# A change to a kernel

A Trainium2 kernel in raw Bass. Each change is traced through the code before it is run; then its result is given, and at the end why.

## The inputs

From the reference program:

~~~python
kernel_name = 'mk_decoder_postln_d2_seqx_r8_f33d34'
~~~

The reference program's inputs, by name, type and shape:

~~~text
x: float32 [128, 64, 128]
ctx_1024: float32 [128, 64, 128]
pos_BxS2: int32 [128, 64]
mask_Bx1xSxS2_ff1: float32 [128, 1, 64, 64]
L0_attn_input_norm_w: float32 [128]
L0_attn_ffn_norm_w: float32 [128]
L0_attn_in_proj_W: float32 [128, 512]
L0_attn_conv_W: float32 [4, 1, 256]
L0_attn_conv_b: float32 [256]
L0_attn_dt_W: float32 [256, 256]
L0_attn_dt_b: float32 [256]
L0_attn_B_W: float32 [256, 64]
L0_attn_C_W: float32 [256, 64]
L0_attn_A_log: float32 [64]
L0_attn_out_proj_W: float32 [256, 128]
L0_attn_gate_W: float32 [128, 256]
L0_attn_up_W: float32 [128, 256]
L0_attn_down_W: float32 [256, 128]
L0_xattn_w_q: float32 [128, 128]
L0_xattn_b_q: float32 [128]
L0_xattn_w_k: float32 [128, 128]
L0_xattn_b_k: float32 [128]
L0_xattn_w_v: float32 [128, 128]
L0_xattn_b_v: float32 [128]
L0_xattn_w_o: float32 [128, 128]
L0_xattn_b_o: float32 [128]
L0_ffn_norm1_w: float32 [128]
L0_ffn_norm2_w: float32 [128]
L0_ffn_wq: float32 [128, 128]
L0_ffn_wk: float32 [128, 128]
L0_ffn_wv: float32 [128, 128]
L0_ffn_wo: float32 [128, 128]
L0_ffn_router_w: float32 [128, 8]
L0_ffn_sh_gate: float32 [128, 256]
L0_ffn_sh_up: float32 [128, 256]
L0_ffn_sh_down: float32 [256, 128]
L0_ffn_e_gate: float32 [8, 128, 256]
L0_ffn_e_up: float32 [8, 128, 256]
L0_ffn_e_down: float32 [8, 256, 128]
L1_attn_Wq: float32 [128, 1024]
L1_attn_Wk: float32 [128, 256]
L1_attn_Wv: float32 [128, 256]
L1_attn_Wo: float32 [1024, 128]
L1_xattn_wq_w: float32 [128, 128]
L1_xattn_wq_b: float32 [128]
L1_xattn_wk_w: float32 [128, 128]
L1_xattn_wk_b: float32 [128]
L1_xattn_wv_w: float32 [128, 128]
L1_xattn_wv_b: float32 [128]
L1_xattn_wo_w: float32 [128, 128]
L1_xattn_wo_b: float32 [128]
L1_ffn_in_proj_w: float32 [4, 384, 128]
L1_ffn_in_proj_b: float32 [4, 384]
L1_ffn_out_proj_w: float32 [4, 128, 128]
L1_ffn_out_proj_b: float32 [4, 128]
L1_ffn_ln1_w: float32 [4, 128]
L1_ffn_ln1_b: float32 [4, 128]
L1_ffn_lin1_w: float32 [4, 512, 128]
L1_ffn_lin1_b: float32 [4, 512]
L1_ffn_lin2_w: float32 [4, 128, 512]
L1_ffn_lin2_b: float32 [4, 128]
L1_ffn_ln2_w: float32 [4, 128]
L1_ffn_ln2_b: float32 [4, 128]
L1_ffn_gate_w: float32 [4, 128]
L1_ffn_gate_b: float32 [4]
~~~

## The kernel

This version passes the check below. Parts that the changes do not touch are left out, as marked.

~~~python
from contextlib import ExitStack
import numpy as np
import concourse.bass as bass
from concourse import mybir
F32 = mybir.dt.float32
BF16 = mybir.dt.bfloat16
I32 = mybir.dt.int32
ACT = mybir.ActivationFunctionType
ALU = mybir.AluOpType
AX = mybir.AxisListType
B, S, D = 128, 64, 128
TILES = B * S // 128
# ... lines 13 to 16 left out
    def __init__(self, sem, per, unit=1):
        self.sem, self.per, self.unit = sem, per, unit
    def at(self, i, k=None):
        v = i * (self.per * self.unit) + ((self.per if k is None else k) * self.unit + 1)
        return max(v, 1) if isinstance(v, int) else v
# ... lines 22 to 26 left out
    def at(self, i, u):
        v = (i - u) * (16 // len(self.sems) * self.per) + (16 * self.per + 1)
        return max(v, 1) if isinstance(v, int) else v
# ... lines 30 to 42 left out
        sem = self.nc.alloc_semaphore(name=f"{self.name}_{name}")
# ... lines 44 to 46 left out
    def counter(self, name, per=1):
        return Signal(self.semaphore(name), per)
# ... lines 49 to 66 left out
def attention8(nc, sems, ps, name, x_in, x_out, w, ctx=None, pre_norm=False, qkv_bias=False, rope=None,
# ... lines 68 to 72 left out
    with ExitStack() as mem:
        st = Stage(nc, sems, mem, name)
        ident = st.sb("ident", [128, 128])
# ... lines 76 to 101 left out
        loads = [(ident[:], w["ident"]), (head_mask[:], w["head_mask"])]
# ... lines 103 to 215 left out
        with nc.Block() as block:
# ... lines 217 to 302 left out
            def _(pe):
                def turn(i, u):
# ... lines 305 to 317 left out
                    for t in range(2):
                        mm = nc.tensor.transpose(lead_ps[:, 128 * t:128 * t + 128], src[:, t, :], ident[:])
                    if has_ctx:
                        for t in range(2):
                            mm = nc.tensor.transpose(lead_ps[:, 256 + 128 * t:384 + 128 * t], c[:, u, t, :], ident[:])
# ... lines 323 to 350 left out
                def scores(i, u):
# ... lines 352 to 365 left out
                    for b in range(4):
                        t, b2 = b // 2, b % 2
                        for g in range(4):
                            rows = slice(32 * g, 32 * g + 32)
# ... lines 370 to 374 left out
                def turn_p(i, u, t):
                    pe.wait_ge(p_ready.sem, p_ready.at(i))
                    pe.wait_ge(pT_ready.sem, pT_ready.at(i, t))
                    for g in range(4):
                        for jj in range(2):
                            c0 = 128 * (2 * g + jj)
                            mm = nc.tensor.transpose(
                                ps[:, 6 + c0 // 512, c0 % 512:c0 % 512 + 128],
                                P_g[:, u, g, t, 2 * jj:2 * jj + 2, :].rearrange("p h k -> p (h k)"), ident[:])
# ... lines 384 to 432 left out
            def _(act):
# ... lines 434 to 468 left out
                def lay_values(i, u):
                    act.wait_ge(v_done.sem, v_done.at(i))
                    act.wait_ge(o_done.sem, o_done.at(i - 2))
                    for h2 in range(2):
                        part = slice(64 * h2, 64 * h2 + 64)
# ... lines 474 to 739 left out
def mamba(nc, sems, ps, dram, x_in, x_out):
    CHUNKS, T, E, N = TILES // 4, 64, 256, 64
    RING = 4
# ... lines 743 to 750 left out
    with ExitStack() as mem:
        st = Stage(nc, sems, mem, "mb")
        ident = st.sb("ident", [128, 128])
# ... lines 754 to 786 left out
        dA = st.sb("dA", [128, RING, 1024])
        m = st.sb("m", [128, RING, 1024])
# ... lines 789 to 805 left out
        pieces_loaded = st.slot_signal("pieces_loaded", PIECE_DMAS)
        set_pool = st.counter("set_pool", 2)
        zeroed = st.counter("zeroed", 3)
        passed = st.counter("passed")
        sp_passed = st.counter("sp_passed")
        set_act = st.counter("set_act", 3)
        set_dve = st.counter("set_dve", 5)
        normed = st.counter("normed", 4)
        nrstd_ready = st.counter("nrstd_ready", 2)
        scaled = st.counter("scaled")
        xT_done = st.counter("xT_done")
        xT_ready = st.counter("xT_ready", 2)
        conv_done = st.counter("conv_done", 2)
        conv_taken = st.counter("conv_taken", 2)
        gates_done = st.counter("gates_done", 2)
        gates_taken = st.counter("gates_taken", 2)
        tanh_x = st.counter("tanh_x", 2)
        tanh_z = st.counter("tanh_z", 2)
        x_scaled = st.counter("x_scaled", 2)
        z_scaled = st.counter("z_scaled", 2)
        x_ready = st.counter("x_ready", 2)
        z_ready = st.counter("z_ready", 2)
        c_proj = st.counter("c_proj")
        cn_ready = st.counter("cn_ready")
        dtp_done = st.counter("dtp_done", 2)
        dtp_taken = st.counter("dtp_taken", 2)
        lp_step = st.counter("lp_step", len(STEPS))
        ut_done = st.counter("ut_done")
        ut_taken = st.counter("ut_taken")
        bc_done = st.counter("bc_done")
        bc_taken = st.counter("bc_taken")
        own_ready = st.counter("own_ready")
        cb_step = st.counter("cb_step")
        cb_ready = st.counter("cb_ready")
        cbu_ready = st.counter("cbu_ready")
        hi_ready = st.counter("hi_ready")
        mid_ready = st.counter("mid_ready")
        rest_ready = st.counter("rest_ready")
        lo_ready = st.counter("lo_ready")
        cz_ready = st.counter("cz_ready", 2)
# ... lines 846 to 855 stand in the diff
        yz_ready = st.counter("yz_ready")
        yzT_done = st.counter("yzT_done")
# ... lines 858 to 865 stand in the diff
        def xc(u, f, j):
            return xz[:, u, 512 * f + 128 * j:512 * f + 128 * j + 128]
        def zs(u, j):
            return xz[:, u, 1024 + 256 * j:1024 + 256 * j + 256]
        def before(sig, i, t, parts=1):
            if t > RING:
                return sig.at(i, parts * (t - RING))
            return sig.at(i - 1, parts * (60 + t if t < RING else 60))
        def loop(eng, chunk, first, last):
            first()
            chunk(0, 0, 3, False)
            with looped(nc, eng, 0, (CHUNKS - 4) // 4) as r:
                for v in range(4):
                    chunk(4 * r + (1 + v), (1 + v) % 2, 3, True)
            for i in range(CHUNKS - 3, CHUNKS):
                chunk(i, i % 2, CHUNKS - 1 - i, True)
            last()
        st.begin()
        with nc.Block() as block:
            @block.sync
            def _(sp):
                def load_x(i):
                    sp.wait_ge(scaled.sem, scaled.at(i - 1))
                    sp.sem_inc(sp_passed.sem, 1)
                    rows = x_rows[bass.ds(512 * i, 512)].rearrange("(b j l) d -> j b l d", b=8, j=4)
                    for j in range(4):
                        sp.dma_start(x[:, j], rows[j]).then_inc(x_loaded.sem, 16)
                def load_res(i, j):
                    sp.wait_ge(y_ready.sem, y_ready.at(4 * i + j - 2))
                    sp.sem_inc(sp_passed.sem, 1)
                    rows = x_rows[bass.ds(512 * i, 512)].rearrange("(b j l) d -> j b l d", b=8, j=4)
                    sp.dma_start(x_res[:, j % 2], rows[j]).then_inc(res_loaded.of(j % 2), 16)
                def spread_pieces(i, j):
                    k, s = 4 * i + j, j % 2
                    sp.wait_ge(lo_ready.sem, lo_ready.at(k))
                    sp.sem_inc(sp_passed.sem, 1)
                    if j >= 2:
                        sp.wait_ge(dt_done.sem, dt_done.at(i, 16 * (j - 2) + 15))
                        sp.sem_inc(sp_passed.sem, 1)
                        sp.wait_ge(ub_done.sem, ub_done.at(i, 16 * (j - 2) + 16))
                        sp.sem_inc(sp_passed.sem, 1)
                    else:
                        sp.wait_ge(dt_done.sem, dt_done.at(i - 1, 16 * (j + 2) + 15))
                        sp.sem_inc(sp_passed.sem, 1)
                        sp.wait_ge(ub_done.sem, ub_done.at(i - 1, min(16 * (j + 2) + 16, T - 1)))
# ... lines 911 to 921 left out
                def first():
                    load_x(0)
                    sp.dma_start(ident[:], dram["ident"]).then_inc(ident_loaded.sem, 16)
# ... lines 925 to 936 left out
                    if lead >= 3:
                        load_x(i + 3)
                    load_res(i, 1)
                    spread_pieces(i, 2)
                    store(i, 0)
                    load_res(i, 2)
                    spread_pieces(i, 3)
                    store(i, 1)
                    load_res(i, 3)
                    if lead:
                        spread_pieces(i + 1, 0)
                    store(i, 2)
                def last():
                    store(CHUNKS - 1, 3)
                    for s in range(2):
                        sp.wait_ge(y_stored.of(s), y_stored.at(4 * CHUNKS - 2 + s, s))
                loop(sp, chunk, first, last)
            @block.tensor
            def _(pe):
                def by_quarters(out, weights, moving, start, stop, grouped=True):
                    for c in range(0, 128, 32):
                        mm = nc.tensor.matmul(out[c:c + 32], weights[:, c:c + 32], moving, start=start, stop=stop,
                                              skip_group_check=not grouped)
                    return mm
                def pieces_here(i, j):
                    pe.wait_ge(pieces_loaded.of(j % 2), pieces_loaded.at(4 * i + j, j % 2))
                def products(dt, ub, v):
                    if dt:
                        i, t = dt
                        pe.wait_ge(dA_ready.sem, dA_ready.at(i, t - 1))
                        if t == 1 or t % 16 == 0:
                            pieces_here(i, t // 16)
                        for pl in range(2):
                            for g in range(2):
                                k = slice(64 * g, 64 * g + 64)
                                mm = nc.tensor.matmul(ps[:, DT + g, 256 * pl:256 * pl + 256], sel[k, pl],
                                                      ur[k, t // 16 % 2, t % 16], start=True, stop=True)
                        mm.then_inc(dt_done.sem, 1)
                    if ub:
# ... lines 976 to 984 stand in the diff
                            for g in range(2):
                                k = slice(64 * g, 64 * g + 64)
                                mm = nc.tensor.matmul(ps[:, UB + 2 * ((t + v) % 2) + g, 256 * pl:256 * pl + 256],
# ... lines 988 to 1003 stand in the diff
                                              stop=tl == 15)
                    mm.then_inc(y_summed.sem, 1)
                def turn(i):
                    pe.wait_ge(scaled.sem, scaled.at(i))
                    for j in range(4):
                        mm = nc.tensor.transpose(ps[:, PJ, 128 * j:128 * j + 128], xn[:, j], ident[:])
                    mm.then_inc(xT_done.sem, 1)
                def conv_tap(i, f, n):
                    half, k = n // 4, n % 4
                    if n == 0:
                        pe.wait_ge(xT_ready.sem, xT_ready.at(i))
                    cols, rows = slice(256 * half, 256 * half + 256), slice(4 * half, 4 * half + 4)
                    mm = by_quarters(ps[:, PJ, cols], w_conv[:, k, 128 * f:128 * f + 128], xT[:, rows, k:k + 64],
                                     k == 0, k == 3)
                    if n == 7:
                        mm.then_inc(conv_done.sem, 1)
                def gates(i, j):
                    if j == 2:
                        pe.wait_ge(gates_taken.sem, gates_taken.at(i, 1))
                    n = j % 2
                    mm = by_quarters(ps[:, PJ, 256 * n:256 * n + 256], xT_tok[:, j],
                                     w_in[:, 2:4].rearrange("p m e -> p (m e)"), True, True)
                    if n == 1:
                        mm.then_inc(gates_done.sem, 1)
                def project_dt(i, u, e, n):
                    half, f = n // 2, n % 2
                    if e == 0 and half == 0:
                        pe.wait_ge(x_ready.sem, x_ready.at(i, f + 1))
                    if e == 1 and n == 0:
                        pe.wait_ge(dtp_taken.sem, dtp_taken.at(i, 1))
                    mm = by_quarters(ps[:, PJ, 256 * half:256 * half + 256], w_dt[:, f, 128 * e:128 * e + 128],
                                     xz[:, u, 512 * f + 256 * half:512 * f + 256 * half + 256], f == 0, f == 1)
                    if n == 3:
                        mm.then_inc(dtp_done.sem, 1)
                def project_c(i, u, n):
                    half, f = n // 2, n % 2
                    if n == 0:
                        pe.wait_ge(x_ready.sem, x_ready.at(i))
                    mm = by_quarters(ps[:, PJ, 256 * half:256 * half + 256], w_c2[:, f],
# ... lines 1043 to 1045 left out
                def turn_u(i, j):
                    pe.wait_ge(lp_step.sem, lp_step.at(i))
                    for v in range(2):
                        for f in range(2):
                            mm = nc.tensor.transpose(ps[:, PJ, E * v + 128 * f:E * v + 128 * f + 128],
                                                     du[:, 1 - v, 512 * f + 128 * j:512 * f + 128 * j + 128], ident[:])
                    mm.then_inc(ut_done.sem, 1)
                def project_bc(i, u, j):
                    pe.wait_ge(ut_taken.sem, ut_taken.at(4 * i + j))
                    for f in range(2):
                        mm = by_quarters(ps[:, PJ, 0:2 * N], xc(u, f, j), w_bc[:, f], f == 0, f == 1)
                    mm.then_inc(bc_done.sem, 1)
                def turn_y(i, u, j):
                    pe.wait_ge(yz_ready.sem, yz_ready.at(4 * i + j))
                    for f in range(2):
                        mm = nc.tensor.transpose(ps[:, PJ, 128 * f:128 * f + 128], ys[:, 128 * f:128 * f + 128], ident[:])
                    mm.then_inc(yzT_done.sem, 1)
                def project_out(i, j):
                    pe.wait_ge(yzT_ready.sem, yzT_ready.at(4 * i + j))
                    for f in range(2):
                        mm = by_quarters(ps[:, PJ, 0:128], yzT[:, f], w_out[:, f], f == 0, f == 1)
# ... lines 1067 to 1132 left out
                        if j == 0:
                            turn_y(i - 1, 1 - u, 3)
                        else:
                            turn_y(i, u, j - 1)
                    if tl == 6 and behind:
                        if j == 0:
                            project_out(i - 1, 3)
                        else:
                            project_out(i, j - 1)
                    if tl == 8:
                        if behind:
                            pe.wait_ge(y_ready.sem, y_ready.at(k - 1))
                        else:
                            pe.wait_ge(bc_taken.sem, bc_taken.at(k + 2))
                    if j == 0:
                        if lead >= 2:
                            if tl == 8:
                                turn(i + 2)
                            elif tl == 10:
                                pe.wait_ge(xT_ready.sem, xT_ready.at(i + 2))
                            if tl in (10, 11, 12, 13):
                                gates(i + 2, tl - 10)
                        if lead and tl == 14:
                            if lead >= 2:
                                pe.wait_ge(gates_taken.sem, gates_taken.at(i + 2))
                            project_c(i + 1, 1 - u, 0)
                            project_c(i + 1, 1 - u, 1)
                        if lead and tl == 15:
                            project_c(i + 1, 1 - u, 2)
                    elif j == 1:
                        if lead and tl == 0:
                            project_c(i + 1, 1 - u, 3)
                        if lead >= 2 and tl >= 8:
                            conv_tap(i + 2, 0, tl - 8)
                    elif lead >= 2 and tl >= 8:
                        if j == 2:
                            conv_tap(i + 2, 1, tl - 8)
                        else:
                            project_dt(i + 2, u, (tl - 8) // 4, (tl - 8) % 4)
# ... lines 1172 to 1182 stand in the diff
                            products(dt, (i, t + 1) if t else None, u)
                        else:
                            products(dt, (i + 1, t + 2 - T) if lead else None, 1 - u)
                def last():
                    contract(CHUNKS - 1, T - 1)
                    pe.wait_ge(y_ready.sem, y_ready.at(4 * CHUNKS - 2))
                    turn_y(CHUNKS - 1, (CHUNKS - 1) % 2, 3)
                    project_out(CHUNKS - 1, 3)
                loop(pe, chunk, first, last)
            @block.scalar
# ... lines 1193 to 1199 stand in the diff
                    act.wait_ge(x_loaded.sem, x_loaded.at(i))
                    act.wait_ge(nrstd_ready.sem, nrstd_ready.at(i - 1, 1))
                    act.wait_ge(xT_done.sem, xT_done.at(i - 1))
                    nc.scalar.activation(xn[:, j], x[:, j], ACT.Square, accum_out=msq[:, j:j + 1]).then_inc(
                        normed.sem, 1)
                def take_turn(i):
                    act.wait_ge(xT_done.sem, xT_done.at(i))
                    act.wait_ge(conv_done.sem, conv_done.at(i - 1))
                    act.wait_ge(gates_done.sem, gates_done.at(i - 1))
                    nc.scalar.activation(xT_tok[:].rearrange("p j t -> p (j t)"), ps[:, PJ, :], ACT.Identity,
                                         scale=norm_w[:, 0:1]).then_inc(xT_ready.sem, 1)
                    nc.scalar.activation(xT[:, :, 1:65].rearrange("p b (j l) -> p j b l", j=4),
                                         ps[:, PJ, :].rearrange("p (j b l) -> p j b l", j=4, b=8), ACT.Identity,
                                         scale=norm_w[:, 0:1]).then_inc(xT_ready.sem, 1)
                def take_conv(i, f):
                    act.wait_ge(conv_done.sem, conv_done.at(i, f + 1))
                    act.wait_ge(x_ready.sem, x_ready.at(i - 1, f + 1))
                    nc.scalar.activation(raw[:, 512 * f:512 * f + 512].rearrange("p (j b l) -> p b j l", j=4, b=8),
                                         ps[:, PJ, :].rearrange("p (b j l) -> p b j l", b=8, j=4), ACT.Identity,
                                         bias=conv_b[:, f:f + 1], scale=0.5).then_inc(conv_taken.sem, 1)
                def take_gates(i, half):
                    act.wait_ge(gates_done.sem, gates_done.at(i, half + 1))
                    act.wait_ge(z_ready.sem, z_ready.at(i - 1, half + 1))
                    nc.scalar.activation(raw[:, 1024 + 512 * half:1536 + 512 * half], ps[:, PJ, :], ACT.Identity,
                                         scale=0.5).then_inc(gates_taken.sem, 1)
                def tanh_of_x(i, u, f):
                    act.wait_ge(conv_taken.sem, conv_taken.at(i, f + 1))
                    act.wait_ge(bc_done.sem, bc_done.at(4 * (i - 2) + 3))
                    cols = slice(512 * f, 512 * f + 512)
                    nc.scalar.activation(xz[:, u, cols], raw[:, cols], ACT.Tanh).then_inc(tanh_x.sem, 1)
                def tanh_of_z(i, u, half):
                    act.wait_ge(gates_taken.sem, gates_taken.at(i, half + 1))
                    act.wait_ge(yz_ready.sem, yz_ready.at(4 * (i - 2) + 3))
                    cols = slice(1024 + 512 * half, 1536 + 512 * half)
                    nc.scalar.activation(xz[:, u, cols], raw[:, cols], ACT.Tanh).then_inc(tanh_z.sem, 1)
                def take_c(i, u):
                    act.wait_ge(c_proj.sem, c_proj.at(i))
                    act.wait_ge(cz_ready.sem, cz_ready.at(4 * (i - 2) + 3))
                    nc.scalar.copy(cn[:, u], ps[:, PJ, :]).then_inc(cn_ready.sem, 1)
# ... lines 1239 to 1264 left out
                def lay_c(i, u, j):
                    k = 4 * i + j
                    act.wait_ge(cn_ready.sem, cn_ready.at(i))
                    if j >= 2:
                        act.wait_ge(y_summed.sem, y_summed.at(i, 16 * (j - 2) + 15))
                    else:
                        act.wait_ge(y_summed.sem, y_summed.at(i - 1, 16 * (j + 2) + 15))
                    for b2 in range(2):
                        p = slice(64 * b2, 64 * b2 + 64)
# ... lines 1274 to 1276 left out
                def take_y(i, j):
                    act.wait_ge(y_summed.sem, y_summed.at(i, 16 * j + 15))
# ... lines 1279 to 1323 left out
                def chunk(i, u, lead, trail):
                    for t in range(T):
                        j, tl = t // 16, t % 16
                        if t + 3 < T:
                            decay(i, t + 3)
                        elif lead and t + 3 > T:
                            decay(i + 1, t + 3 - T)
# ... lines 1331 to 1378 left out
            def _(pool):
# ... lines 1380 to 1393 left out
                def gate_x(i, u, f):
                    pool.wait_ge(tanh_x.sem, tanh_x.at(i, f + 1))
                    cols = slice(512 * f, 512 * f + 512)
                    nc.gpsimd.tensor_tensor(xz[:, u, cols], xz[:, u, cols], raw[:, cols], ALU.mult).then_inc(x_scaled.sem, 1)
                    pool.wait_ge(x_scaled.sem, x_scaled.at(i, f + 1))
                    nc.gpsimd.tensor_tensor(xz[:, u, cols], xz[:, u, cols], raw[:, cols], ALU.add).then_inc(x_ready.sem, 1)
                def gate_z(i, u, half):
                    pool.wait_ge(tanh_z.sem, tanh_z.at(i, half + 1))
                    cols = slice(1024 + 512 * half, 1536 + 512 * half)
                    nc.gpsimd.tensor_tensor(xz[:, u, cols], xz[:, u, cols], raw[:, cols], ALU.mult).then_inc(z_scaled.sem, 1)
                    pool.wait_ge(z_scaled.sem, z_scaled.at(i, half + 1))
                    nc.gpsimd.tensor_tensor(xz[:, u, cols], xz[:, u, cols], raw[:, cols], ALU.add).then_inc(z_ready.sem, 1)
                def step_size(i, u, first, last):
                    for h, n in STEPS[first:last]:
                        cols = slice(512 * h, 512 * h + 512)
                        e, p, d = ex[:, cols], lp[:, cols], du[:, 0, cols]
# ... lines 1410 to 1417 left out
                        elif n == 11:
                            pool.wait_ge(x_ready.sem, x_ready.at(i, h + 1))
                            ins = nc.gpsimd.tensor_tensor(du[:, 1, cols], d, xz[:, u, cols], ALU.mult)
# ... lines 1421 to 1482 left out
                def chunk(i, u, lead, trail):
                    for t in range(T):
# ... lines 1485 to 1524 left out
            def _(dve):
                def gate_x(i):
                    for f in range(2):
                        dve.wait_ge(tanh_x.sem, tanh_x.at(i, f + 1))
                        cols = slice(512 * f, 512 * f + 512)
                        dve.sem_inc(x_scaled.sem, 1)
                        nc.vector.scalar_tensor_tensor(xz[:, i, cols], xz[:, i, cols], 1.0, raw[:, cols], ALU.add,
                                                       ALU.mult).then_inc(x_ready.sem, 1)
                def first_steps():
                    for n in range(1, 12):
                        for h in range(2):
                            cols = slice(512 * h, 512 * h + 512)
                            e, p, d = ex[:, cols], lp[:, cols], du[:, 0, cols]
                            if n == 1:
                                dve.wait_ge(dtp_taken.sem, dtp_taken.at(0, h + 1))
                                ins = nc.vector.tensor_scalar(e, e, 0.11, None, ALU.min)
                            else:
                                dve.wait_ge(lp_step.sem, lp_step.at(0, 2 * n - 3 + h))
                            if n == 2:
                                ins = nc.vector.tensor_scalar(p, e, LOG1P[4], LOG1P[3], ALU.mult, ALU.add)
                            elif n in (3, 5, 7, 9):
                                ins = nc.vector.tensor_tensor(p, p, e, ALU.mult)
                            elif n in (4, 6, 8):
                                ins = nc.vector.tensor_scalar(p, p, LOG1P[4 - n // 2], None, ALU.add)
                            elif n == 10:
                                ins = nc.vector.tensor_scalar(d, p, 1e-3, 0.1, ALU.max, ALU.min)
                            elif n == 11:
                                dve.wait_ge(x_ready.sem, x_ready.at(0, h + 1))
                                ins = nc.vector.tensor_tensor(du[:, 1, cols], d, xz[:, 0, cols], ALU.mult)
                            ins.then_inc(lp_step.sem, 1)
                def own_rows(j):
                    dve.wait_ge(bc_taken.sem, bc_taken.at(j))
                    dve.wait_ge(hi_ready.sem, hi_ready.at(j - 1))
                    nc.vector.tensor_tensor(tm[:, 2 * E:3 * E].rearrange("p (c n) -> p c n", c=4), own_b[:],
                                            bc_tok[:, 0:N].rearrange("p (a n) -> p a n", a=1).to_broadcast([128, 4, N]),
                                            ALU.mult).then_inc(own_ready.sem, 1)
                    dve.wait_ge(cb_ready.sem, cb_ready.at(j - 1))
                    nc.vector.tensor_tensor(cb_prod[:], bc_tok[:, 0:N], bc_tok[:, N:2 * N], ALU.mult).then_inc(
                        cb_step.sem, 1)
                def split_rest(j):
                    dve.wait_ge(hi_ready.sem, hi_ready.at(j))
                    dve.wait_ge(lo_ready.sem, lo_ready.at(j - 1))
                    nc.vector.tensor_tensor(rest[:], tm[:], pc[:, j % 2, 0], ALU.subtract).then_inc(rest_ready.sem, 1)
                def split_lo(j):
                    dve.wait_ge(mid_ready.sem, mid_ready.at(j))
                    dve.wait_ge(rest_ready.sem, rest_ready.at(j))
                    nc.vector.tensor_tensor(pc[:, j % 2, 2], rest[:], pc[:, j % 2, 1], ALU.subtract).then_inc(
                        lo_ready.sem, 1)
                def weigh_bc(i, j):
                    k = 4 * i + j
# ... lines 1575 to 1602 stand in the diff
                    dve.wait_ge(res_loaded.of(j % 2), res_loaded.at(k, j % 2))
                    dve.wait_ge(y_stored.of(j % 2), y_stored.at(k - 2, j % 2))
                    nc.vector.tensor_tensor(y[:, j % 2], ps[:, PJ, 0:128], x_res[:, j % 2], ALU.add).then_inc(y_ready.sem, 1)
                def first():
                    nc.vector.memset(bl[:], 0.0).then_inc(zeroed.sem, 1)
                    nc.vector.memset(cz[:], 0.0).then_inc(zeroed.sem, 1)
                    dve.wait_ge(w_loaded.sem, w_loaded.at(0))
                    for k in range(4):
                        nc.vector.tensor_tensor(w_conv[:, k], w_conv[:, k], w_in[:, 0:2].rearrange("p m e -> p (m e)"),
                                                ALU.mult).then_inc(set_dve.sem, 1)
                    dve.wait_ge(set_act.sem, set_act.at(0))
                    nc.vector.tensor_scalar(a_neg[:], a_neg[:], -1.0, None, ALU.mult).then_inc(set_dve.sem, 1)
                    gate_x(0)
                    first_steps()
                    own_rows(0)
                    split_rest(0)
                    split_lo(0)
                    weigh_bc(0, 0)
                    own_rows(1)
                    split_rest(1)
                    split_lo(1)
                    weigh_bc(0, 1)
                    gate_x(1)
# ... lines 1626 to 1642 stand in the diff
                            elif lead:
                                weigh_bc(i + 1, j - 2)
                def last():
                    output(CHUNKS - 1, 3)
                loop(dve, chunk, first, last)
def rope_tables(nc, sems, dram, tables):
    PARTS = 128 // 8
    N = B * S // PARTS
    TWO_PI = 2 * np.pi
    C1 = 6.28125
    C2 = float(np.float32(np.floor((TWO_PI - C1) * 2.0 ** 21) / 2.0 ** 21))
    C3 = float(TWO_PI - C1 - C2)
    ROUND = 1.5 * 2.0 ** 23
    PI_IN = 3.1415925
    with ExitStack() as mem:
        st = Stage(nc, sems, mem, "rope")
        freq = st.sb("freq", [128, 1])
        sign = st.sb("sign", [128, 1])
        pos_i = st.sb("pos_i", [128, N], I32)
        angle = st.sb("angle", [128, N])
        count = st.sb("count", [128, 2, N])
        turned = st.sb("turned", [128, 2, N])
        loaded = st.dma_signal("loaded", 2 + PARTS)
        cast = st.counter("cast", 2)
        reduced = st.counter("reduced", 14)
        sine = st.counter("sine", 2)
        signed = st.counter("signed")
        stored = st.dma_signal("stored", 2 * PARTS)
        st.begin()
        with nc.Block() as block:
            @block.sync
            def _(sp):
                sp.dma_start(freq[:], dram["rope_freq"]).then_inc(loaded.sem, 16)
                sp.dma_start(sign[:], dram["rope_sign"]).then_inc(loaded.sem, 16)
                for c in range(PARTS):
                    sp.dma_start(pos_i[8 * c:8 * c + 8, :], bcast_rows(dram["pos"][N * c:N * c + N], 8)).then_inc(
                        loaded.sem, 16)
                for z, ready in enumerate((sine, signed)):
                    sp.wait_ge(ready.sem, ready.at(0, 1))
# ... lines 1682 to 1713 left out
def mlp(nc, sems, ps, dram, x_skip, x_in, x_out):
    CHUNKS = TILES // 4
    FIRST, LO, HI, LAST = -3, 4, CHUNKS - 4, CHUNKS + 2
    with ExitStack() as mem:
        st = Stage(nc, sems, mem, "s")
        ident = st.sb("ident", [128, 128])
# ... lines 1720 to 1743 left out
        loads = [(ident[:], dram["ident"]), (norm_w[:], dram["s0norm_w"]), (wg[:], dram["s0wg"][:, 0]),
# ... lines 1745 to 1775 left out
        with nc.Block() as block:
# ... lines 1777 to 1807 left out
            def _(pe):
                def turn(i, u):
                    pe.wait_ge(xn_ready.sem, xn_ready.at(i))
                    pe.wait_ge(hT_ready.sem, hT_ready.at(i - 1))
                    for t in range(4):
                        mm = nc.tensor.transpose(ps[:, 6, 128 * t:128 * t + 128], xn[:, u % 2, t], ident[:])
                    mm.then_inc(xT_done.sem, 1)
                def gate_up(i, u, f):
                    pe.wait_ge(hT_ready.sem, hT_ready.at(i))
                    pe.wait_ge(gu_ready.sem, gu_ready.at(i - 1, f + 1))
                    half = slice(128 * f, 128 * f + 128)
# ... lines 1819 to 1959 left out
def moe_sort(nc, sems, ps, dram, kept, x_in, xn_out):
# ... lines 1961 to 1964 left out
    with ExitStack() as mem:
        st = Stage(nc, sems, mem, "ms")
        ident = st.sb("ident", [128, 128])
# ... lines 1968 to 1970 left out
        before = st.sb("before", [128, 128])
# ... lines 1972 to 2001 left out
        loads = [(ident[:], dram["ident"]), (norm_w[:], dram["monorm_w"]), (wr[:], dram["router"]),
                 (order[:], bcast_rows(dram["order"])), (before[:], dram["rt_before"]),
# ... lines 2004 to 2022 left out
        with nc.Block() as block:
# ... lines 2024 to 2043 left out
            def _(pe):
                def turn(i):
                    pe.wait_ge(xn_ready.sem, xn_ready.at(i))
                    pe.wait_ge(hT_ready.sem, hT_ready.at(i - 2))
                    for t in range(4):
                        mm = nc.tensor.transpose(ps[:, 5 + i % 2, 128 * t:128 * t + 128], xn[:, i % 4, t], ident[:])
# ... lines 2050 to 2065 left out
                nc.tensor.matmul(ps[:, 0, 0:E], before[:], row_sum[:], start=True, stop=True)
# ... lines 2067 to 2215 left out
def moe_experts(nc, sems, ps, dram, kept, xn_in, y_out):
# ... lines 2217 to 2219 left out
    with ExitStack() as mem:
        st = Stage(nc, sems, mem, "mx")
        ident = st.sb("ident", [128, 128])
# ... lines 2223 to 2229 left out
        loads = [(ident[:], dram["ident"]), (norm_w[:], dram["monorm_w"])]
# ... lines 2231 to 2244 left out
        with nc.Block() as block:
# ... lines 2246 to 2275 left out
            def _(pe):
                def turn(i):
                    pe.wait_ge(fetched[i % DEEP], 64 * (i // DEEP + 1))
                    pe.wait_ge(xT_ready.sem, xT_ready.at(i - 1))
                    for t in range(4):
                        mm = nc.tensor.transpose(ps[:, 6, 128 * t:128 * t + 128], tk[:, i % DEEP, t], ident[:])
# ... lines 2282 to 2350 left out
def moe_join(nc, sems, ps, dram, kept, x_skip, x_in, y_in, x_out):
# ... lines 2352 to 2354 left out
    with ExitStack() as mem:
        st = Stage(nc, sems, mem, "mj")
# ... lines 2357 to 2389 left out
        with nc.Block() as block:
# ... lines 2391 to 2433 left out
            def _(pe):
                def gate_up(i, f):
                    pe.wait_ge(gu_ready.sem, gu_ready.at(i - 1, f + 1))
                    half = slice(128 * f, 128 * f + 128)
# ... lines 2438 to 2528 left out
def gqa(nc, sems, ps, dram, x_in, x_out):
# ... lines 2530 to 2532 left out
    with ExitStack() as mem:
        st = Stage(nc, sems, mem, "gq")
        ident = st.sb("ident", [128, 128])
# ... lines 2536 to 2571 left out
        loads = [(ident[:], dram["ident"]), (wq[:], dram["g_wq"]), (wk[:], dram["g_wk"]), (wv[:], dram["g_wv"]),
# ... lines 2573 to 2623 left out
        with nc.Block() as block:
# ... lines 2625 to 2655 left out
            def _(pe):
                def turn_x(i, u):
                    pe.wait_ge(qt_taken.sem, qt_taken.at(i - 1, 2))
                    pe.wait_ge(x_loaded.of(u), x_loaded.at(i, u))
                    for t in range(2):
                        mm = nc.tensor.transpose(ps[:, A, 128 * t:128 * t + 128], x[:, u, t], ident[:])
# ... lines 2662 to 2679 left out
                def turn_q(i, t, vp):
# ... lines 2681 to 2690 left out
                    for g in range(4):
                        cell = ps[:, A, 256 * (g // 2):256 * (g // 2) + 256].rearrange("p (b g q) -> p g b q", b=2, g=2)
                        c = 512 * vp + 128 * g
                        mm = nc.tensor.transpose(cell[:, g % 2], qr[:, t, c:c + 128], ident[:])
                    mm.then_inc(qt_done.sem, 1)
                def turn_k(i):
# ... lines 2697 to 2701 left out
                    for c in range(4):
                        mm = nc.tensor.transpose(ps[:, A, 128 * c:128 * c + 128], kr[:, 128 * c:128 * c + 128], ident[:])
                    mm.then_inc(kt_done.sem, 1)
                def scores(i, u):
# ... lines 2706 to 2708 left out
                    for t in range(2):
                        for pair in range(4):
                            for b2 in range(2):
                                for v2 in range(2):
                                    rows = slice(64 * v2, 64 * v2 + 64)
# ... lines 2714 to 2720 left out
                def turn_p(i, u):
                    pe.wait_ge(p_ready.sem, p_ready.at(i))
                    pe.wait_ge(biased.sem, biased.at(min(i + 1, QUADS - 1) if isinstance(i, int) else i + 1))
                    for t in range(2):
                        for v2 in range(2):
                            for pair in range(4):
                                c = 1024 * v2 + 512 * t + 128 * pair
                                mm = nc.tensor.transpose(ps[:, 2 * t + v2, 128 * pair:128 * pair + 128],
                                                         p[:, u % 2, c:c + 128], ident[:])
                        mm.then_inc(pT_done.sem, 1)
                def values(i, u, t):
# ... lines 2732 to 2738 left out
                    for pair in range(4):
                        for v2 in range(2):
                            for b2 in range(2):
                                rows = slice(64 * b2, 64 * b2 + 64)
# ... lines 2743 to 2753 left out
                def turn_back(i):
                    pe.wait_ge(yT_ready.sem, yT_ready.at(i))
                    for t in range(2):
                        mm = nc.tensor.transpose(ps[:, O + 1, 128 * t:128 * t + 128], yT[:, 128 * t:128 * t + 128], ident[:])
# ... lines 2758 to 2904 left out
            def _(dve):
# ... lines 2906 to 2912 left out
                def rotate_q(i, t, vp):
                    dve.wait_ge(d_done.sem, d_done.at(i, 2 * t + vp + 1))
                    dve.wait_ge(q_turned.sem, q_turned.at(i - 1, t + 1))
                    half = slice(512 * vp, 512 * vp + 512)
# ... lines 2917 to 2981 left out
def route(nc, sems, ps, dram, x_in, plan):
# ... lines 2983 to 2985 left out
    with ExitStack() as mem:
        st = Stage(nc, sems, mem, "rt")
        x = st.sb("x", [128, TILES, 128])
        average = st.sb("average", [128, 2])
        before = st.sb("before", [128, 128])
# ... lines 2991 to 3003 left out
        both = st.sb("both", [128, E])
# ... lines 3005 to 3015 left out
        loads = [(average[:], dram["rt_average"]), (before[:], dram["rt_before"]), (number[:], dram["rt_number"]),
# ... lines 3017 to 3033 left out
        with nc.Block() as block:
# ... lines 3035 to 3049 left out
            def _(pe):
# ... lines 3051 to 3061 left out
                nc.tensor.matmul(ps[:, 2, 0:E], before[:], both[:], start=True, stop=True)
# ... lines 3063 to 3125 left out
def expert_ffn(nc, sems, ps, dram, t_in, t_out, plan):
# ... lines 3127 to 3129 left out
    with ExitStack() as mem:
        st = Stage(nc, sems, mem, "ef")
        ident = st.sb("ident", [128, 128])
# ... lines 3133 to 3181 left out
        with nc.Block() as block:
            @block.sync
            def _(sp):
                sp.dma_start(ident[:], dram["ident"]).then_inc(w_loaded.sem, 16)
# ... lines 3186 to 3211 left out
            def _(pe):
                def turn(i, u):
                    pe.wait_ge(loaded.of(u), loaded.at(i, u))
                    pe.wait_ge(turn_taken.sem, turn_taken.at(i - 1))
                    for t in range(4):
                        mm = nc.tensor.transpose(ps[:, 6, 128 * t:128 * t + 128], tk[:, u, t], ident[:])
# ... lines 3218 to 3229 left out
                def back(i):
                    pe.wait_ge(down_taken.sem, down_taken.at(i))
                    pe.wait_ge(res_taken.sem, res_taken.at(i - 1))
                    for t in range(4):
                        mm = nc.tensor.transpose(ps[:, 5, 128 * t:128 * t + 128], fT[:, 128 * t:128 * t + 128], ident[:])
# ... lines 3235 to 3313 left out
        st = Stage(nc, sems, mem, "cb")
# ... lines 3315 to 3435 left out
def more_layout(a, inp):
# ... lines 3437 to 3451 left out
    a["mb_conv_b"] = inp[t + "conv_b"].reshape(2, 128).T
    rows = lambda w: w.reshape(2, 128, -1).transpose(1, 0, 2)
    a["mb_dt"], a["mb_dt_b"] = rows(inp[t + "dt_W"]), inp[t + "dt_b"].reshape(2, 128).T
# ... lines 3455 to 3493 left out
    a["ex_wg"], a["ex_bg"] = inp[t + "gate_w"].T, inp[t + "gate_b"]
# ... lines 3495 to 3501 left out
def host_layout(inp):
# ... lines 3503 to 3509 left out
    a["ident"] = np.eye(128, dtype=f)
# ... lines 3511 to 3529 left out
def stage_weights(dram, prefix, names):
    return {n: dram[prefix + n] for n in names} | {"ident": dram["ident"], "head_mask": dram["head_mask"]}
def build(nc, dram, out):
    with ExitStack() as sems:
        ps = sems.enter_context(nc.psum_tensor("ps", [128, 8, 512], F32))
# ... lines 3535 to 3551 left out
        def mixture(src, dst):
# ... lines 3553 to 3559 left out
            w = {"wqk": dram["ea_wqk"], "wvo": dram["ea_wvo"], "bo": dram["ea_bo"], "ln": dram["ea_ln"],
                 "ident": dram["ident"], "head_mask": dram["head_mask"]}
# ... lines 3562 to 3584 left out
~~~

## The check

Each version is built for the chip and then run in the instruction-level simulator with its race detector on. The run must end, and the outputs must be finite and agree with the reference within bounds. A version can fail by a data race, a semaphore race, a deadlock, NaN or inf, wrong values, a read of memory that it has not written, or a refusal by the build. The simulator fills memory that was never written with NaN and refuses most reads of bytes that still belong to an earlier tile.

## Change 1, to the kernel above

~~~diff
--- before.py
+++ after.py
@@ -846,10 +846,10 @@
         dt_done = st.counter("dt_done", T - 1)
         dA_ready = st.counter("dA_ready", T - 1)
         ub_done = st.counter("ub_done", T - 1)
-        mp_ready = st.counter("mp_ready", T - 1)
-        md_ready = st.counter("md_ready", 2 * (T - 1))
-        hp_ready = st.counter("hp_ready", T - 2)
-        hd_ready = st.counter("hd_ready", 2 * (T - 2))
+        mp_ready = st.counter("mp_ready", 2 * (T - 1))
+        md_ready = st.counter("md_ready", T - 1)
+        hp_ready = st.counter("hp_ready", 2 * (T - 2))
+        hd_ready = st.counter("hd_ready", T - 2)
         y_summed = st.counter("y_summed", T - 1)
         y_taken = st.counter("y_taken")
         y_fixed = st.counter("y_fixed")
@@ -858,8 +858,8 @@
         yzT_ready = st.counter("yzT_ready")
         out_done = st.counter("out_done")
         y_ready = st.counter("y_ready")
-        PE_PART = slice(704, 1024)
-        DVE_PARTS = [slice(0, 352), slice(352, 704)]
+        PE_PARTS = [slice(704, 864), slice(864, 1024)]
+        DVE_PART = slice(0, 704)
         def state(u, t, cols):
             bank = UB + 2 * ((t + u) % 2)
             return ps[:, bank:bank + 2, :].rearrange("p g n -> p (g n)")[:, cols]
@@ -976,9 +976,9 @@
                         i, t = ub
                         s, tl = t // 16 % 2, t % 16
                         if t >= 2:
-                            pe.wait_ge(md_ready.sem, md_ready.at(i, 2 * (t - 1)))
+                            pe.wait_ge(md_ready.sem, md_ready.at(i, t - 1))
                         else:
-                            pe.wait_ge(md_ready.sem, md_ready.at(i - 1, 2 * (T - 2 + t)))
+                            pe.wait_ge(md_ready.sem, md_ready.at(i - 1, T - 2 + t))
                         if tl == 0:
                             pieces_here(i, t // 16)
                         for pl in range(2):
@@ -988,16 +988,17 @@
                                                       bl[k, s, tl, 128 * pl:128 * pl + 128], ur[k, s, tl],
                                                       start=g == 0 or pl == 0, stop=g == 0, skip_group_check=g == 1)
                         mm.then_inc(ub_done.sem, 1)
-                def add_decayed(i, u, t):
-                    pe.wait_ge(mp_ready.sem, mp_ready.at(i, t))
-                    by_quarters(state(u, t, PE_PART), ident, m[:, t % RING, PE_PART], False, True, False).then_inc(hp_ready.sem, 1)
+                def add_decayed(i, u, t, h):
+                    pe.wait_ge(mp_ready.sem, mp_ready.at(i, 2 * (t - 1) + h + 1))
+                    by_quarters(state(u, t, PE_PARTS[h]), ident, m[:, t % RING, PE_PARTS[h]], False, True, False).then_inc(
+                        hp_ready.sem, 1)
                 def contract(i, t):
                     j, tl = t // 16, t % 16
                     if t == 1 or tl == 0:
                         pe.wait_ge(cz_ready.sem, cz_ready.at(4 * i + j))
                         pe.wait_ge(y_taken.sem, y_taken.at(4 * i + j - 1))
-                    pe.wait_ge(mp_ready.sem, mp_ready.at(i, t))
-                    pe.wait_ge(md_ready.sem, md_ready.at(i, 2 * t))
+                    pe.wait_ge(mp_ready.sem, mp_ready.at(i, 2 * t))
+                    pe.wait_ge(md_ready.sem, md_ready.at(i, t))
                     for pr in range(4):
                         mm = nc.tensor.matmul(ps[32 * pr:32 * pr + 32, YB, 0:E], cz[:, j % 2, pr, 32 * tl:32 * tl + 32],
                                               m[:, t % RING, 256 * pr:256 * pr + 256], start=t == 1 or tl == 0,
@@ -1172,11 +1173,13 @@
                 def chunk(i, u, lead, trail):
                     for t in range(T):
                         if 1 <= t < T - 1:
-                            add_decayed(i, u, t)
+                            add_decayed(i, u, t, 0)
                         if t >= 2:
                             contract(i, t - 1)
                         elif t == 0 and trail:
                             contract(i - 1, T - 1)
+                        if 1 <= t < T - 1:
+                            add_decayed(i, u, t, 1)
                         side(i, u, t // 16, t % 16, lead, trail)
                         dt = (i, t + 3) if t + 3 < T else (i + 1, t + 3 - T) if lead and t + 3 > T else None
                         if t < T - 2:
@@ -1193,7 +1196,7 @@
             def _(act):
                 def decay(i, t):
                     act.wait_ge(dt_done.sem, dt_done.at(i, t))
-                    act.wait_ge(md_ready.sem, before(md_ready, i, t, 2))
+                    act.wait_ge(md_ready.sem, before(md_ready, i, t))
                     nc.scalar.activation(dA[:, t % RING].rearrange("p (g n) -> p g n", g=2), ps[:, DT:DT + 2, :], ACT.Exp, scale=a_neg[:, 0:1]).then_inc(
                         dA_ready.sem, 1)
                 def norm(i, j):
@@ -1575,28 +1578,27 @@
                     dve.wait_ge(cb_step.sem, cb_step.at(k))
                     dve.wait_ge(cbu_ready.sem, cbu_ready.at(k - 1))
                     nc.vector.tensor_reduce(cb[:], cb_prod[:], AX.X, ALU.add).then_inc(cb_ready.sem, 1)
-                def decay_pe_part(i, u, t):
-                    dve.wait_ge(dA_ready.sem, dA_ready.at(i, t))
-                    dve.wait_ge(y_summed.sem, before(y_summed, i, t))
+                def decay_pe_part(i, u, t, h):
+                    if h == 0:
+                        dve.wait_ge(dA_ready.sem, dA_ready.at(i, t))
+                        dve.wait_ge(y_summed.sem, before(y_summed, i, t))
                     if t == 1:
                         dve.wait_ge(ub_done.sem, ub_done.at(i, 1))
                     else:
-                        dve.wait_ge(hp_ready.sem, hp_ready.at(i, t - 1))
-                    nc.vector.tensor_tensor(m[:, t % RING, PE_PART], dA[:, t % RING, PE_PART], state(u, t - 1, PE_PART),
+                        dve.wait_ge(hp_ready.sem, hp_ready.at(i, 2 * (t - 2) + h + 1))
+                    cols = PE_PARTS[h]
+                    nc.vector.tensor_tensor(m[:, t % RING, cols], dA[:, t % RING, cols], state(u, t - 1, cols),
                                             ALU.mult).then_inc(mp_ready.sem, 1)
-                def decay_part(i, u, t, g):
+                def decay_part(i, u, t):
                     if t > 1:
-                        dve.wait_ge(hd_ready.sem, hd_ready.at(i, 2 * (t - 2) + g + 1))
-                    cols = DVE_PARTS[g]
-                    nc.vector.tensor_tensor(m[:, t % RING, cols], dA[:, t % RING, cols], state(u, t - 1, cols),
+                        dve.wait_ge(hd_ready.sem, hd_ready.at(i, t - 1))
+                    nc.vector.tensor_tensor(m[:, t % RING, DVE_PART], dA[:, t % RING, DVE_PART], state(u, t - 1, DVE_PART),
                                             ALU.mult).then_inc(md_ready.sem, 1)
-                def add_part(i, u, t, g):
-                    if g == 0:
-                        dve.wait_ge(ub_done.sem, ub_done.at(i, t + 1))
-                    dve.wait_ge(md_ready.sem, md_ready.at(i, 2 * (t - 1) + g + 1))
-                    cols = DVE_PARTS[g]
-                    h = state(u, t, cols)
-                    nc.vector.tensor_tensor(h, m[:, t % RING, cols], h, ALU.add).then_inc(hd_ready.sem, 1)
+                def add_part(i, u, t):
+                    dve.wait_ge(ub_done.sem, ub_done.at(i, t + 1))
+                    dve.wait_ge(md_ready.sem, md_ready.at(i, t))
+                    h = state(u, t, DVE_PART)
+                    nc.vector.tensor_tensor(h, m[:, t % RING, DVE_PART], h, ALU.add).then_inc(hd_ready.sem, 1)
                 def output(i, j):
                     k = 4 * i + j
                     dve.wait_ge(out_done.sem, out_done.at(k))
@@ -1626,17 +1628,16 @@
                 def chunk(i, u, lead, trail):
                     for t in range(1, T):
                         j, tl = t // 16, t % 16
-                        decay_pe_part(i, u, t)
+                        decay_pe_part(i, u, t, 0)
                         if t >= 2:
-                            add_part(i, u, t - 1, 0)
-                            add_part(i, u, t - 1, 1)
+                            add_part(i, u, t - 1)
+                        decay_pe_part(i, u, t, 1)
                         if tl == 7 and (j > 0 or trail):
                             if j == 0:
                                 output(i - 1, 3)
                             else:
                                 output(i, j - 1)
-                        decay_part(i, u, t, 0)
-                        decay_part(i, u, t, 1)
+                        decay_part(i, u, t)
                         if tl == 11:
                             if j < 2:
                                 weigh_bc(i, j + 2)
~~~

### Trace

1. The diff, hunk by hunk.
 - Counters: `mp_ready` becomes 126 per chunk, `md_ready` 63, `hp_ready` 124, `hd_ready` 62.
 - Column splits: `PE_PARTS` = 704:864 and 864:1024. `DVE_PART` = 0:704, one piece.
 - `products`: the wait before the `ub` matmuls counts `md_ready` once per step.
 - `add_decayed`: takes `h`, waits for `mp_ready` 2(t-1)+h+1, and writes 160 columns of PSUM state by quarters.
 - `contract`: waits for `mp_ready` 2t and `md_ready` t.
 - PE `chunk`: half 0 comes before `contract`, half 1 after it.
 - ACT `decay`: `before(md_ready, i, t)`, without the factor 2.
 - DVE: `decay_pe_part(…, h)`, and single `decay_part` and `add_part`.
 - DVE `chunk`: pe half 0, `add_part(t-1)`, pe half 1, output, `decay_part`.

2. Counts. `at(0, k)` gives k+1, so the tested value carries an offset of one, alike for every counter.
 - `mp_ready`: t=1 gives counts 1 and 2; t=63 gives 125 and 126, matching 2(T-1).
 - `hp_ready`: the PE adds for t=1..62 give 124. DVE at t=2 waits for 1 and 2, and at t=63 for 2*61+1=123 and 124.
 - `hd_ready`: `add_part(t-1)` for t=2..63 gives 62. `decay_part(t)` waits for t-1, at most 62.
 - `md_ready`: 63 per chunk. For `ub` step t=0 of the next chunk the wait is T-2=62, and for t=1 it is 63.

 Every count agrees with its `per`.

3. Can `dA` or `m` slots be overwritten early? `dA` slot t%4 was last read by the three products of step t-4. On DVE `decay_part(t-4)` is the last of them, and it carries the `md_ready` increment. `before(md_ready, i, t)` gives t-4 for t>4; at t=1 it gives 61 of the previous chunk (slot 61%4=1), and at t=4 it gives 60 (slot 0). On PE, the `m` slot is read by `contract(t-4)` and by the adds t-4. The `y_summed` wait stays in half 0, and half 1 and `decay_part` follow on the same queue. PE matmuls complete in program order, and `contract(t-4)` runs at loop trip t-3, after both add halves of t-4. The slots are protected.

4. Does half 1 lack a wait for `dA_ready`? `if h == 0:` holds it. Half 1 is later on the same DVE queue, so ACT's write is already complete there. For t=1 both halves wait for `ub_done` 1, which covers state 0.

5. Can the engines deadlock? On PE at trip t: add(t,0) needs mp(t,0); contract(t-1) needs mp 2(t-1) and md t-1; add(t,1) needs mp(t,1); ub(t+1) needs md t. On DVE: pe(t,0) needs hp(t-1,0); `add_part(t-1)` needs ub(t-1); pe(t,1) needs hp(t-1,1), which PE issues at trip t-1 behind contract(t-2); then `decay_part(t)`. By hand, t=1: both pe halves need ub(0), and half 0 also waits for `dA_ready` and `y_summed`. PE runs add(1,0), then add(1,1). At t=2, DVE gets hp 1 and hp 2, and ub(1) was done before. At t=63 PE has no add; `contract(62)` needs counts already given. No cycle appears in the printed lines.

6. Does ub(t+1) overwrite unread state? It writes the bank pair of state(t-1). `md_ready` t is given by `decay_part(t)`, after both pe halves have read state(t-1). Its own semaphore covers only its own completion, but pe(t,0) and pe(t,1) are earlier entries of a strict FIFO engine. Ordered.

7. Accumulation bits. `add_decayed` runs with start False on columns that ub(t) wrote. Adding half 1 later than half 0 changes no bit, and ub(t+2), the next start in those banks, comes later on PE. The numbers stay right so far.

8. Which banks do the new halves share? `state` maps column c to bank `UB + 2*((t+u)%2)` plus c//512. Columns 704:864 are columns 192:352 of the second bank, and 864:1024 are 352:512 of that same bank. `DVE_PART` 0:704 covers the first bank and columns 0:192 of the second. So both PE halves and the tail of the DVE part lie in one 2 KiB bank, on all 128 partitions, hence in all four quadrants.

9. What orders DVE's accesses to that bank against PE's write of half 1? Earlier, `decay_pe_part(t)` waited for the whole PE add of t-1 before reading, and `add_part(t-1)` came after it. Now `decay_pe_part(i, u, t, 0)` waits for `hp_ready.at(i, 2 * (t - 2) + h + 1)` with h=0, which is add(t-1,0) only.

 At t=2, chunk 0: DVE waits for hp count 1 and then reads state(1) columns 704:864. PE's add(1,1) writes state(1) columns 864:1024, issued after add(1,0). Count 1 says nothing about it.

 Then `add_part(1)` reads and writes 0:704 of state(1), touching the second bank again, still before the wait for hp count 2 in pe(2,1).

10. Could another wait close it? `dA_ready` t comes from dt(t), issued by PE at trip t-3. `y_summed` reaches t-4. `ub_done` for `add_part(t-1)` is ub(t-1), issued at trip t-2. `md_ready` t-1 is DVE's own. add(t-1,1) is issued at trip t-1, later than all of these. At a middle trip t=20: hp count 37 is add(19,0); PE then runs contract(18) and only afterwards add(19,1), while DVE may be in pe(20,0) or the 704-column add. Nothing closes it.

11. Does timing hide it? add(t-1,1) becomes ready at mp(t-1,1), before DVE starts the long `decay_part(t-1)`, so PE often finishes first. That is likelihood, not an order: a PE queue delayed by `contract` or `side` reaches DVE's accesses. The bytes are disjoint, so values may stay right in a simulator. Yet the Trainium skill's PSUM page says a TensorE write and a VectorE read or write in one bank and quadrant at once collide even at disjoint columns, and that guarding must be by bank and quadrant.

12. Remaining places. The output step keeps its waits and its `PJ` bank. The widest changed DVE operand, 704 fp32 across two adjacent banks, has one tensor input in PSUM and the other in SBUF, as before; the old 352:704 piece already crossed the bank boundary. Left-out lines that might use these counters cannot be judged.

13. Weighing. Counts, slots, accumulation and progress hold. The one fault found is the unordered pair of PE's add(t-1,1) against DVE's pe(t,0) and `add_part(t-1)` in the second state bank, first at t=2 of chunk 0. The forecast is a data race by PSUM bank conflict. What remains uncertain is whether the detector judges missing order or only actual overlap.

Verdict before the run: it fails with a data race (chance of passing: 21 in 100).

### Result

The version failed with a data race.

~~~text
PsumBankConflict: PSUM bank conflict (core 0): DVE READ(ps) and the earlier PE WRITE(ps) both use PSUM bank 3, partitions 0-31, and nothing orders them: the earlier instruction is PE instruction #297 and engine DVE is only synchronized with PE instructions through #296.
Prior Instruction I-1868 :  PE Matmult wait:S[mb_mp_ready]>=3 out=[dt.float32@ps_set+1888:[[4096, 32], [1, 160]]] in=[dt.float32@mb_m_set+1888:[[4096, 128], [1, 160]], dt.float32@mb_ident_set:[[128, 128], [1, 32]]] start_tensor_calc=False stop_tensor_calc=True tile_size=(128, 32) tile_position=(0, 0) 
Current Instruction I-23738 : DVE TensorTensor wait:S[mb_hp_ready]>=2 out=[dt.float32@mb_m_set+2752:[[4096, 128], [1, 160]]] in=[dt.float32@mb_dA_set+2752:[[4096, 128], [1, 160]], dt.float32@ps_set+1728:[[4096, 128], [1, 160]]] op=AluOpType.mult  update:S[mb_mp_ready]++1
~~~

## Trying a fix

Step 9 found this. In bank 3, PE #297 writes from `ps_set+1888`, columns 864:1024 of state(1); DVE reads from 1728, columns 704:864, after `mb_hp_ready>=2`, count 1, covering only #296. `decay_pe_part` half 0 must wait for both adds of t-1, protecting `add_part` too.

~~~diff
--- before.py
+++ after.py
@@ -1586,5 +1586,5 @@
                         dve.wait_ge(ub_done.sem, ub_done.at(i, 1))
                     else:
-                        dve.wait_ge(hp_ready.sem, hp_ready.at(i, 2 * (t - 2) + h + 1))
+                        dve.wait_ge(hp_ready.sem, hp_ready.at(i, 2 * (t - 1)))
                     cols = PE_PARTS[h]
                     nc.vector.tensor_tensor(m[:, t % RING, cols], dA[:, t % RING, cols], state(u, t - 1, cols),
~~~

Count 2(t-1) includes `add_decayed` half 1 of t-1, so both DVE halves and `add_part` follow it; at t=63 it is 124, the full count. That PE add needs only `mp_ready` of t-1 and an earlier `contract`, so no cycle arises. PE's next writes to this bank follow `md_ready` t. Column splits, interleaving and accumulation bits stay as they are. A second hidden fault in left-out lines is the main risk; passing is likely. Chance of passing: 90 in 100.

The patched version passed the check.

The run confirms that waiting for 2(t-1) `hp_ready` counts orders the bank, without a deadlock or a second fault; it was not run on a chip. This cures the fault. It gives up the start of DVE's half 0 beside PE's half 1 of t-1, and half 1's wait now repeats half 0's. "needs only `mp_ready` of t-1 and an earlier `contract`" is too narrow: earlier `side` and `products` calls also precede that add.

## Why change 1 failed

The deciding rule, in the message and on the Trainium skill's PSUM page, is by bank and 32-partition quadrant, even for disjoint columns. Before the change, one `hp_ready.at(i, t - 1)` covered the whole PE add before DVE's first touch of the bank. On a chip, accesses that overlap in time are not arbitrated: they raise `PSUM_COLLISION`, with wrong reads. How often they would overlap was not run.

The trace in hindsight. The forecast was right. Steps 8, 9 and 10 decided it and hold: the shared bank, the wait for half 0 only at t=2 of chunk 0, and no other wait that closes the gap. Step 11's remark that values may stay right was not run. Step 13's doubt is settled: the message objects that "nothing orders them". The `add_part(1)` pair in step 9 is a second face of the same fault, not reported; the patched version orders it by the wait for both halves in `decay_pe_part`. The left-out lines limited only step 12 and the unseen start-up in step 5.

To carry over. When one PE write into PSUM is split into column pieces with a semaphore count each, map every piece to its 2 KiB bank and 32-partition quadrants. Check that each access by another engine is ordered, before or after, against every piece in the same bank and quadrant, not only against the piece whose columns it touches.
